# A change to a kernel

A Trainium2 kernel in raw Bass. Each change is traced through the code before it is run; then its result is given, and at the end why.

## The reference

~~~python
import numpy as np
import jax
import jax.numpy as jnp
def _softmax(x, axis=-1):
    return jax.nn.softmax(x, axis=axis)
def _gelu(x):
    return jax.nn.gelu(x, approximate=True)
def _silu(x):
    return jax.nn.silu(x)
def _sigmoid(x):
    return jax.nn.sigmoid(x)
def _layernorm(x, axis=-1, eps=1e-05):
    m = jnp.mean(x, axis=axis, keepdims=True)
    v = jnp.var(x, axis=axis, keepdims=True)
    return (x - m) / jnp.sqrt(v + eps)
def _scatter_add(tgt, idx, src, axis=0):
    return tgt.at[idx].add(src)
def _segment_sum(src, seg, n):
    return jax.ops.segment_sum(src, seg, n)
kernel_name = 'mk_adj_preln_d1_adj_r2_48ab88'
def setup_inputs(seed: int=0):
    np.random.seed(seed)
    _w = jnp.asarray
    def _rec_inputs():
        import jax
        import jax.numpy as jnp
        _gk = jax.random.key(seed)
        x = -0.0005207 + 1.001 * jax.random.normal(jax.random.fold_in(_gk, 1), (8192, 128), jnp.float32)
        _w = (1.0 + jnp.arange(8192, dtype=jnp.float32)) ** (-0.5)
        _w = _w / _w.mean()
        _pij = jnp.clip(0.00195312 * _w[:, None] * _w[None, :], 0.0, 1.0)
        _a = jax.random.uniform(jax.random.fold_in(_gk, 2), (8192, 8192)) < _pij
        adj = _a.astype(jnp.int32)
        return (x, adj)
    x, adj = _rec_inputs()
    def _L0_gnn_setup():
        import jax, jax.numpy as jnp
        import numpy as np
        ALPHA = 0.2
        NEG_INF = -9000000000000000.0
        key = jax.random.key(seed)
        k1, k2, k3, k4 = jax.random.split(key, 4)
        N, F_in, F_out = (4096, 128, 128)
        x = jax.random.normal(k1, (N, F_in), dtype=jnp.float32)
        adj = jax.random.randint(k2, (N, N), 0, 2, dtype=jnp.int32)
        W = jax.random.normal(k3, (F_in, F_out), dtype=jnp.float32) * (1.0 / np.sqrt(F_in))
        a = jax.random.normal(k4, (2 * F_out, 1), dtype=jnp.float32) * 0.05
        return {'x': x, 'adj': adj, 'W': W, 'a': a}
    _L0_gnn_all = _L0_gnn_setup()
    _L0_gnn_in = {k: v for k, v in _L0_gnn_all.items() if k in ('W', 'a')}
    del _L0_gnn_all
    return {'x': x, 'adj': adj, 'L0_gnn_W': _L0_gnn_in['W'], 'L0_gnn_a': _L0_gnn_in['a']}
def reference(x, adj, L0_gnn_W, L0_gnn_a):
    import jax
    import jax.numpy as jnp
    def _L0_gnn_ref(x, adj, W, a):
        import jax, jax.numpy as jnp
        import numpy as np
        ALPHA = 0.2
        NEG_INF = -9000000000000000.0
        h = x @ W
        F_out = h.shape[1]
        a1 = a[:F_out, 0]
        a2 = a[F_out:, 0]
        s1 = h @ a1
        s2 = h @ a2
        e = jax.nn.leaky_relu(s1[:, None] + s2[None, :], negative_slope=ALPHA)
        scores = jnp.where(adj > 0, e, NEG_INF)
        attention = jax.nn.softmax(scores, axis=1)
        h_prime = attention @ h
        return jax.nn.elu(h_prime)
    h = jnp.maximum(_layernorm(x, axis=-1), 0.0)
    x = x + _L0_gnn_ref(h, adj, L0_gnn_W, L0_gnn_a)
    return x
_drawn_inputs = setup_inputs
def setup_inputs(seed=0):
    import zlib
    import numpy as np
    out = dict(_drawn_inputs(seed))
    spreads = {}
    factors = {}
    for name, (base, spread) in spreads.items():
        noise = np.random.default_rng([zlib.crc32(name.encode()), seed]).standard_normal(out[name].shape)
        drawn = base * np.exp(spread * noise) if base else spread * noise
        out[name] = jnp.asarray(drawn.astype(out[name].dtype))
    for name, factor in factors.items():
        out[name] = (out[name] * factor).astype(out[name].dtype)
    return out
~~~

## The kernel

This version passes the check below. Parts that the changes do not touch are left out, as marked.

~~~python
import concourse.bass as bass
from concourse import mybir
from contextlib import ExitStack
dt = mybir.dt
ALU = mybir.AluOpType
ACT = mybir.ActivationFunctionType
AX = mybir.AxisListType
ALPHA = 0.2
EPS = 1e-5
TWO, SIGN = 0x40, 0x80
EDGE = TWO | SIGN
TWO4, SIGN4 = TWO * 0x01010101, SIGN * 0x01010101
FP16_TOP = 32768.0
def build(nc, x, adj, W, a, out):
    N, F = x.shape
    P = 128
    NB = N // P
    NQ = 4
    QC = N // NQ
    NH = 2
    CC = QC // NH
    NS = 4
    NT = CC // 128
    NK = 4
    NJ = NH * NT * NK
    NI = NB // 2
    CH = 2 * NH
    R = F + 1
    UW = 2 * R + 6
    CW = CC // 4
    G = NJ // NK
    XP = 4
    GP = G // XP
    f32, f16, u32 = dt.float32, dt.float16, dt.uint32
    x_tiles = x.rearrange("(n l m r) f -> n m l r f", l=4, m=32, r=2)
    x_quarters = x.rearrange("(g i p m) f -> g p i m f", g=NQ, p=P, m=GP)
    out_tiles = out.rearrange("(n l m r) f -> n m l r f", l=4, m=32, r=2)
    adj_view = adj.rearrange("(n l s e r) (g c) -> g r s n e l c", l=4, s=NS, e=8, r=2, g=NQ)
    ctx = ExitStack()
    with ctx:
# ... lines 41 to 44 left out
        def sem(name):
            return ctx.enter_context(nc.semaphore(name))
        raw = sb("raw", [P, CH * NS * CC], dt.int32)
        edge = sb("edge", [P, NH, NS * CC], dt.uint8)
        code = sb("code", [P, NH, NS * CC], dt.int8)
        minus = sb("minus", [P, NH, NS * CW], u32)
        plus = sb("plus", [P, NH, NS * CW], u32)
        uv = sb("uv", [P, NJ, 2 * UW], f16)
        s2row = sb("s2row", [P, QC], f32)
        s1bias = sb("s1bias", [P, NB, NS], f32)
        s1_now = sb("s1_now", [P, 2, NS], f32)
        a_plus = sb("a_plus", [P, NB], f32)
        a_now = sb("a_now", [P, 2], f32)
        a_minus = sb("a_minus", [P, NB], f32)
        h_bound = sb("h_bound", [P, 1], f32)
        mean_h = sb("mean_h", [P, F], f32)
# ... lines 61 to 67 left out
        w_sb = sb("w_sb", [P, F], f32)
# ... lines 69 to 72 left out
        s1col = sb("s1col", [P, NB], f32)
        small = sb("small", [P, 20], f32)
        hn_t_high = sb("hn_t_high", [P, G // 2, NK * P], f32)
        bexp = sb("bexp", [P, 2, NJ], f32)
        bscaled = sb("bscaled", [P, 2, NJ], f32)
        uv_more = sb("uv_more", [P, 2, NK, F], f32)
        zmax = sb("zmax", [P, 2, NB], f32)
        hn = sb("hn", [P, 4, NQ, F], f32)
        slot_words = NS * CC
        raw_slot = [raw[:, q * slot_words:(q + 1) * slot_words].rearrange("p (s c) -> p s c", s=NS)
# ... lines 83 to 86 left out
        x_sb = uv_flat[:, 0:2 * NB * F].bitcast(f32).rearrange("p (i g m f) -> p i g m f", i=XP, g=NQ, f=F)
        low_start = 3 * NJ // 4 * 2 * UW
        hn_t_low = uv_flat[:, low_start:low_start + N].bitcast(f32).rearrange("p (m n) -> p m n", n=NK * P)
        hn_t = [hn_t_low[:, m, :] for m in range(G // 2)] + [hn_t_high[:, m, :] for m in range(G // 2)]
        hn_t_parts = [t[:, GP * i:GP * (i + 1), :] for t in (hn_t_low, hn_t_high[:, :, :]) for i in range(2)]
        ring2 = [t[:, :, :].rearrange("p i c -> p (i c)")[:, 0:NK * F].rearrange("p (k f) -> p k f", f=F)
                 for t in (scaled_plus, both)]
        uv32 = [[hn[:, 0, :, :], hn[:, 1, :, :]], [hn[:, 2, :, :], hn[:, 3, :, :]], ring2,
                [uv_more[:, w, :, :] for w in range(2)]]
        UVR = len(uv32)
        fallback, y, ymin, yexp, positive, xres, result = [
            hn[:, i // 2, 2 * (i % 2):2 * (i % 2) + 2, :] for i in range(7)]
        early = uv_flat[:, low_start - N:low_start].bitcast(f32)
# ... lines 100 to 107 stand in the diff
        s2_turned = uv_flat[:, 0:2 * NJ * 32].bitcast(f32).rearrange("p (j a) -> p j a", a=32)
        edge_words = [edge[:, h, :].bitcast(u32) for h in range(NH)]
        code_words = [code[:, h, :].bitcast(u32) for h in range(NH)]
        acc_plus = [bank(f"acc_plus{i}") for i in range(2)]
# ... lines 112 to 123 stand in the diff
        adj_landed = [sem(f"adj_landed{q}") for q in range(CH)]
        adj_landed_pool = [sem(f"adj_landed_pool{q}") for q in range(CH)]
        ident_ready = sem("ident_ready")
        ones_ready = sem("ones_ready")
        weights_step = sem("weights_step")
# ... lines 129 to 140 stand in the diff
        evac_act = sem("evac_act")
        s1_mm = sem("s1_mm")
        s1_transposed = sem("s1_transposed")
        s1_spread_mm = sem("s1_spread_mm")
        s1bias_ready = sem("s1bias_ready")
        s2_mm = sem("s2_mm")
        s2_copied = sem("s2_copied")
        s1col_ready = sem("s1col_ready")
        zmax_ready = sem("zmax_ready")
        minus_one = sem("minus_one")
        s2_step = sem("s2_step")
        s2max_ready = sem("s2max_ready")
        bexp_ready = sem("bexp_ready")
        aexp_ready = sem("aexp_ready")
        mean_step = sem("mean_step")
# ... lines 156 to 172 left out
        masks_ready = sem("masks_ready")
        chunk_summed = sem("chunk_summed")
        pair_factors = sem("pair_factors")
        plus_scaled = sem("plus_scaled")
        both_added = sem("both_added")
        sums_ready = sem("sums_ready")
        finish_step = sem("finish_step")
        elu_exp = sem("elu_exp")
        xres_landed = sem("xres_landed")
        result_ready = sem("result_ready")
# ... lines 183 to 190 stand in the diff
        def half(n, q):
            return q // 2 if isinstance(n, int) and n == 0 else q % NH
        def load_first(eng, q):
            for s in range(NS):
                for g in range(NQ):
                    eng.dma_start(raw_slot[q][32 * g:32 * g + 32, s, :],
                                  adj_view[g, q % 2, s, 0, :, :, CC * (q // 2):CC * (q // 2 + 1)])\
                        .then_inc(adj_landed[q], 16)
        def load_rows(eng, n, q, landed):
            for s in range(2):
                for g in (0, 2, 1, 3):
                    eng.dma_start(raw_rows[q][32 * g:32 * g + 32, s, :],
                                  adj_view[g, q // 2, 2 * (q % 2) + s, n, :, :, :]).then_inc(landed, 16)
        def load_x(eng, i, quarters, landed):
            for g in quarters:
                eng.dma_start(x_sb[:, i, g, :, :], x_quarters[g, :, i, :, :])\
                    .then_inc(landed, 16)
        def by_set(gr):
            return hn_t_parts[gr // GP].rearrange("f t (k n) -> f k t n", k=NK)[:, gr % GP, :, :]\
# ... lines 210 to 217 stand in the diff
            eng.wait_ge(hn_act, gr + 1 - pool_groups(gr))
            if pool_groups(gr):
                eng.wait_ge(hn_pool, pool_groups(gr))
        def evacs_dve(gr):
            return len([g for g in DVE_EVACS if g <= gr])
        def wait_evacuated(eng, gr):
            if evacs_dve(gr):
                eng.wait_ge(evac_dve, evacs_dve(gr))
            if gr + 1 > evacs_dve(gr):
                eng.wait_ge(evac_act, gr + 1 - evacs_dve(gr))
        def lows_dve(gr):
            return len([g for g in LOW_DVE if g <= gr])
# ... lines 230 to 236 left out
        def low_part(eng, gr, w):
            lo = uv[:, NK * gr:NK * gr + NK, UW * w + R:UW * w + R + F]
            hi = uv[:, NK * gr:NK * gr + NK, UW * w:UW * w + F]
            return eng.tensor_tensor(lo, uv32[gr % UVR][w], hi, ALU.subtract)
        @block.sync
        def _(sp):
            for g in range(NQ):
                load_x(sp, 0, (g,), x_started[g])
            sp.dma_start(w_sb[:, :], W).then_inc(w_landed, 16)
            for i in range(2):
                sp.dma_start(a_sb[:, i:i + 1], a[i * F:(i + 1) * F, :]).then_inc(w_landed, 16)
            for i in range(1, XP):
                load_x(sp, i, range(NQ), x_landed[i])
# ... lines 250 to 265 left out
            sp.wait_ge(result_ready, NI)
            sp.dma_start(out_tiles[NI - 1, :, :, :, :], result[:, :, :]).then_inc(result_stored, 16)
            sp.wait_ge(result_stored, 16 * NI)
        @block.gpsimd
        def _(pool):
            pool.memset(ident[:, :], 0.0).then_inc(ident_ready, 1)
            pool.wait_ge(ident_ready, 1)
            pool.affine_select(out=ident[:, :], in_=ident[:, :], compare_op=ALU.not_equal, fill=1.0,
                               base=0, pattern=[[-1, P]], channel_multiplier=1).then_inc(ident_ready, 1)
            pool.wait_ge(ident_ready, 2)
# ... lines 276 to 293 stand in the diff
            def den_lows(h):
                pool.wait_ge(den_high, h + 1)
                pool.tensor_tensor(den_columns(h, R + F), den_values(h), den_columns(h, F), ALU.subtract)\
                    .then_inc(den_low, 1)
            for gr in range(G):
                if gr % NT == 0:
                    den_lows(gr // NT)
                for w in range(1 if gr in LOW_DVE else 2):
                    pool.wait_ge(high_ready, 2 * gr + w + 1)
                    low_part(pool, gr, w).then_inc(low_pool, 1)
# ... lines 304 to 307 left out
        def _(act):
# ... lines 309 to 320 left out
            def fetch_s1(n, par):
                act.activation(s1_now[:, par:par + 1, :], s1bias[:, bass.ds(2 * n + par, 1), :], ACT.Copy)\
                    .then_inc(s1_fetched, 1)
            def chunk(n, q):
                signs(n, q, range(NS))
            def s1bias_at(n, q, s):
                b = 2 * n + parity(n, q)
                return s1bias[:, bass.ds(b, 1), s:s + 1].rearrange("p b s -> p (b s)")
            def scale_plus(pair, par):
                first = isinstance(pair, int) and pair == 0
                act.wait_ge(chunk_summed, CH * pair + (3 + par if first else NH * par + NH))
                act.wait_ge(pair_factors, pair + 1)
                act.activation(scaled_plus[:, par, :], acc_plus[par][:, 0:2 * R], ACT.Copy,
# ... lines 334 to 340 left out
            def root(i):
                part = slice(i * NB // XP, (i + 1) * NB // XP)
                act.wait_ge(var_ready, i + 1)
                act.activation(ln[:, 2, part], ln[:, 1, part], ACT.Sqrt).then_inc(root_ready, 1)
            def normalise(gr):
                act.wait_ge(rstd_ready, gr // GP + 1)
                if gr >= 4:
                    act.wait_ge(turned, gr - 3)
                for g in range(NQ):
                    b = NQ * gr + g
                    ins = act.activation(hn[:, gr % 4, g, :], x_sb[:, gr // GP, g, gr % GP, :], ACT.Identity,
                                         scale=ln[:, 7, b:b + 1], bias=ln[:, 3, b:b + 1])
                ins.then_inc(hn_act, 1)
            def evacuate(gr):
                act.wait_ge(turned, gr + 1)
                act.activation(by_set(gr), by_node(work[gr % 4]), ACT.Relu,
                               accum_out=colsum[:, gr:gr + 1]).then_inc(evac_act, 1)
            def s2_rows(i):
                act.wait_ge(s2_turned_parts, i + 1)
                act.activation(s2row[:, 512 * i:512 * (i + 1)].rearrange("p (m b k) -> p m k b", k=NK, b=32),
                               s2_ps[i % 2][:, :].rearrange("p (m k b) -> p m k b", k=NK, b=32),
                               ACT.Copy).then_inc(s2_copied, 1)
            def spread_wa():
                act.wait_ge(pe_weights, 3)
                act.activation(wa_rep[:, :, :], misc_ps[:, 128:130].rearrange("p (i o) -> p i o", o=1)
                               .to_broadcast([P, 2, 32]), ACT.Copy).then_inc(wa_ready, 1)
# ... lines 367 to 371 left out
            evacuate(0)
            evacuate(1)
            normalise(4)
            evacuate(2)
            normalise(5)
            evacuate(3)
            root(2)
            evacuate(4)
            normalise(8)
            evacuate(5)
            evacuate(6)
            normalise(9)
            root(3)
            evacuate(7)
# ... lines 386 to 392 stand in the diff
            act.activation(small[:, 3:4], small[:, 2:3], ACT.Sqrt, scale=float(F)).then_inc(bound_root, 1)
            act.wait_ge(minus_one, 1)
            act.activation(small[:, 11:12], small[:, 7:8], ACT.Exp)
            evacuate(14)
            s2_rows(1)
            act.wait_ge(s1bias_ready, 1)
            act.wait_ge(s2_copied, 2)
            signs(0, 0, (0, 1, 2, 3))
            def den_highs(h):
# ... lines 402 to 408 stand in the diff
                ins.then_inc(s1col_ready, 1)
            def row_factors():
                act.wait_ge(s1col_ready, 1)
                for i in range(2):
                    act.activation(zmax[:, i, :], s1col[:, :], ACT.Relu, scale=(2 * i - 1) * (1.0 - ALPHA),
                                   bias=small[:, 18 + i:19 + i]).then_inc(zmax_ready, 1)
                act.wait_ge(zmax_ready, 2)
                act.activation(a_plus[:, :], zmax[:, 0, :], ACT.Exp, scale=-1.0).then_inc(aexp_ready, 1)
                act.activation(a_minus[:, :], zmax[:, 1, :], ACT.Exp, scale=-1.0).then_inc(aexp_ready, 1)
            def high_parts(gr):
                for w in range(2):
                    act.wait_ge(uv32_ready, 2 * gr + w + 1)
                    act.activation(uv[:, NK * gr:NK * gr + NK, UW * w:UW * w + F],
                                   uv32[gr % UVR][w], ACT.Copy).then_inc(high_ready, 1)
            act.wait_ge(s2_turned_parts, XP)
            act.wait_ge(s2_step, 2)
            act.activation(bexp[:, 0, :], s2_turned[:, :, 0], ACT.Exp, bias=small[:, 16:17]).then_inc(bexp_ready, 1)
            act.activation(bexp[:, 1, :], s2_turned[:, :, 0], ACT.Exp, bias=small[:, 17:18],
                           scale=ALPHA).then_inc(bexp_ready, 1)
            act.wait_ge(weights_step, 6)
            act.wait_ge(bexp_ready, 2)
            act.activation(bscaled[:, :, :], bexp[:, :, :], ACT.Copy, scale=small[:, 8:9]).then_inc(bscaled_ready, 1)
# ... lines 431 to 438 stand in the diff
            signs(0, 1, (1,))
            high_parts(2)
            signs(0, 1, (2, 3))
            high_parts(3)
            high_parts(4)
            signs(0, 2, (0,))
            high_parts(5)
            signs(0, 2, (1, 2))
            high_parts(6)
# ... lines 448 to 491 left out
            act.wait_ge(plus_scaled, NB - 2)
            fetch_factors(NI - 1)
            scale_plus(NI - 1, 0)
            scale_plus(NI - 1, 1)
            elu_exponential(NI - 1)
        @block.vector
        def _(dve):
            dve.memset(ones[:, :], 1.0).then_inc(ones_ready, 1)
            dve.memset(small[:, 7:8], -1.0).then_inc(minus_one, 1)
# ... lines 501 to 550 stand in the diff
                for gr in groups:
                    dve.wait_ge(turned, gr + 1)
                    dve.tensor_scalar(by_set(gr), by_node(work[gr % 4]), 0.0, None, ALU.max, ALU.add,
                                      accum_out=colsum[:, gr:gr + 1]).then_inc(evac_dve, 1)
            def weights():
                dve.wait_ge(w_landed, 48)
                dve.tensor_tensor(w_sq, w_sb[:, :], w_sb[:, :], ALU.mult).then_inc(weights_step, 1)
                dve.wait_ge(pe_weights, 1)
                dve.tensor_copy(w_t, misc_ps[:, 0:F]).then_inc(weights_step, 1)
            def weights_largest():
                dve.wait_ge(pe_weights, 3)
                dve.reduce_max(small[:, 2:3], misc_ps[:, 256:256 + F], AX.X).then_inc(weights_step, 1)
            def bound():
                dve.wait_ge(bound_root, 1)
                dve.tensor_scalar(h_bound[:, :], small[:, 3:4], 1e-30, None, ALU.max).then_inc(weights_step, 1)
                dve.wait_ge(weights_step, 4)
                dve.reciprocal(small[:, 6:7], h_bound[:, :]).then_inc(weights_step, 1)
                dve.wait_ge(weights_step, 5)
# ... lines 569 to 587 stand in the diff
            def s2_shifts():
                dve.wait_ge(max_mm, 1)
                dve.reduce_max(small[:, 1:2], max_ps, AX.X).then_inc(s2max_ready, 1)
                dve.wait_ge(s2max_ready, 1)
                dve.wait_ge(minus_one, 5)
                dve.tensor_scalar(small[:, 16:20], small[:, 12:16], small[:, 1:2], None, ALU.mult).then_inc(s2_step, 1)
            def s2_turn(i):
                dve.wait_ge(s2_mm, i + 1)
                if i == 0:
                    wait_normalised(dve, GP - 1)
                dve.transpose(s2_turned[:, 16 * i:16 * (i + 1), :].rearrange("p (t k) a -> p t k a", k=NK),
                              s2_ps[i % 2][:, :].rearrange("p (t k b) -> p t k b", b=32, k=NK))\
                    .then_inc(s2_turned_parts, 1)
            def first_edges(q):
                dve.wait_ge(adj_landed[q], 256)
                if q >= 2:
                    dve.wait_ge(code_ready, q - 1)
                dve.tensor_scalar(edge[:, q % 2, :], raw_slot[q].rearrange("p s c -> p (s c)"),
                                  0.0, float(EDGE), ALU.is_gt, ALU.mult).then_inc(edge_dve, 1)
            def edges(n, par):
                for s2 in range(2):
# ... lines 609 to 615 left out
                    dve.tensor_scalar(edge[:, :, 2 * s2 * CC:(2 * s2 + 2) * CC].rearrange("p h (s c) -> p s h c", c=CC),
                                      raw_rows[q].rearrange("p s (h c) -> p s h c", c=CC),
                                      0.0, float(EDGE), ALU.is_gt, ALU.mult).then_inc(edge_dve, 1)
            def codes(n, q):
# ... lines 620 to 622 left out
                dve.wait_ge(signs_ready, NS * c + NS)
                dve.scalar_tensor_tensor(code_words[slot], code_words[slot], TWO4, edge_words[slot],
                                         ALU.bitwise_xor, ALU.bitwise_and).then_inc(code_ready, 1)
            def masks(n, q, first=False):
                c = CH * n + q
                slot = q % 2
                dve.wait_ge(code_ready, c + 1)
                if not first:
                    dve.wait_ge(chunk_summed, c - 1)
                dve.transpose(plus[:, slot, :].rearrange("p (t s a) -> p s t a", s=NS, a=32),
                              code_words[slot].rearrange("p (s t b) -> p s t b", s=NS, b=32))\
                    .then_inc(code_turned, 1)
                dve.wait_ge(code_turned, c + 1)
                dve.tensor_scalar(minus[:, slot, :], plus[:, slot, :], SIGN4, 1,
                                  ALU.bitwise_and, ALU.logical_shift_right).then_inc(masks_ready, 1)
            def chunk(n, q):
                codes(n, q)
                masks(n, q)
            def add_minus(b, par):
                dve.wait_ge(plus_scaled, b + 1)
                dve.scalar_tensor_tensor(both[:, par, :], acc_minus[par][:, 0:2 * R], a_minus[:, bass.ds(b, 1)],
                                         scaled_plus[:, par, :], ALU.mult, ALU.add).then_inc(both_added, 1)
                dve.wait_ge(both_added, b + 1)
                dve.tensor_tensor(sums[:, par, :], both[:, par, 0:R], both[:, par, R:2 * R],
                                  ALU.add).then_inc(sums_ready, 1)
            def finish(pair, first=False):
                base = FINISH_STEPS * pair
                if not first:
                    dve.wait_ge(result_ready, pair)
                dve.wait_ge(sums_ready, 2 * pair + 2)
                dve.tensor_scalar(empty[:, :], sums[:, :, F], 0.0, None, ALU.is_equal).then_inc(finish_step, 1)
                dve.scalar_tensor_tensor(den[:, :], sums[:, :, F], 0.0, sums[:, :, F],
                                         ALU.is_equal, ALU.add).then_inc(finish_step, 1)
                dve.wait_ge(finish_step, base + 2)
                dve.reciprocal(rden[:, :], den[:, :]).then_inc(finish_step, 1)
                for par in range(2):
                    dve.tensor_scalar(fallback[:, par, :], mean_h[:, :], empty[:, par:par + 1], None,
                                      ALU.mult).then_inc(finish_step, 1)
                dve.wait_ge(finish_step, base + 3)
                dve.tensor_scalar(rscale[:, :], rden[:, :], h_bound[:, :], None, ALU.mult).then_inc(finish_step, 1)
                dve.wait_ge(finish_step, base + 6)
                for par in range(2):
                    ins = dve.scalar_tensor_tensor(y[:, par, :], sums[:, par, 0:F], rscale[:, par:par + 1],
                                                   fallback[:, par, :], ALU.mult, ALU.add)
                ins.then_inc(finish_step, 1)
                dve.wait_ge(finish_step, base + 7)
                dve.tensor_scalar(ymin[:, :, :], y[:, :, :], 0.0, None, ALU.min).then_inc(finish_step, 1)
            def put_result(pair, first=False):
                base = FINISH_STEPS * pair
                dve.wait_ge(xres_landed, 16 * pair + 16)
                dve.scalar_tensor_tensor(positive[:, :, :], y[:, :, :], 0.0, xres[:, :, :],
                                         ALU.max, ALU.add).then_inc(finish_step, 1)
                dve.wait_ge(finish_step, base + 9)
                dve.wait_ge(elu_exp, pair + 1)
                if not first:
                    dve.wait_ge(result_stored, 16 * pair)
                dve.scalar_tensor_tensor(result[:, :, :], yexp[:, :, :], -1.0, positive[:, :, :],
                                         ALU.add, ALU.add).then_inc(result_ready, 1)
            def column_means():
                wait_evacuated(dve, G - 1)
                dve.reduce_sum(colmean[:, :], colsum[:, :], AX.X).then_inc(mean_step, 1)
                dve.wait_ge(mean_step, 1)
                dve.tensor_scalar(colmean_rep, ones[:, :], colmean[:, :], 1.0 / N,
                                  ALU.mult, ALU.mult).then_inc(mean_step, 1)
            variances(0)
            inverse_roots(0)
            weights()
            for i in range(1, XP):
# ... lines 691 to 712 stand in the diff
                    dve.wait_ge(low_pool, lows_pool(gr - UVR))
                    dve.wait_ge(low_dve, lows_dve(gr - UVR))
                h4 = work[gr % HB][:, :].rearrange("p (k f) -> p k f", k=NK)
                for w in range(2):
                    factor = bscaled[:, w, NK * gr:NK * gr + NK].rearrange("p (k o) -> p k o", o=1)\
                        .to_broadcast([P, NK, F])
                    dve.tensor_tensor(uv32[gr % UVR][w], h4, factor, ALU.mult).then_inc(uv32_ready, 1)
            def low(gr):
                dve.wait_ge(high_ready, 2 * gr + 2)
                low_part(dve, gr, 1).then_inc(low_dve, 1)
            codes(0, 0)
# ... lines 724 to 747 stand in the diff
            scaled_factors(8)
            codes(0, 2)
            scaled_factors(9)
# ... lines 751 to 764 stand in the diff
            dve.wait_ge(aexp_ready, 2)
            add_minus(0, 0)
            add_minus(1, 1)
            def iteration(n, first=False):
                if not first:
                    edges(n, 0)
                    chunk(n, 0)
                chunk(n, 1)
                edges(n, 1)
                chunk(n, 2)
                if not first:
                    add_minus(2 * n - 1, 1)
                finish(n - 1, first=first)
                chunk(n, 3)
                put_result(n - 1, first=first)
                add_minus(2 * n, 0)
            iteration(1, first=True)
            with dve.Fori(2, NI) as n:
                iteration(n)
            add_minus(NB - 1, 1)
# ... lines 785 to 787 left out
        def _(pe):
            pe.wait_ge(w_landed, 48)
            pe.wait_ge(ident_ready, 2)
            pe.transpose(misc_ps[:, 0:F], w_sb[:, :], ident[:, :]).then_inc(pe_weights, 1)
            pe.wait_ge(weights_step, 2)
            pe.matmul(misc_ps[:, 256:256 + F], ones[:, :], w_sq, start=True, stop=True)\
                .then_inc(pe_weights, 1)
            pe.matmul(misc_ps[:, 128:130], w_t, a_sb[:, :], start=True, stop=True).then_inc(pe_weights, 1)
            def quarters_of(i):
                part = hn_t_low if i < 2 else hn_t_high[:, :, :]
                sets = part.rearrange("f m (k g b) -> f g (m k) b", k=NK, g=NQ)
                nodes = part.rearrange("f m (k g b) -> f g m b k", k=NK, g=NQ)
                first = GP * (i % 2)
                return sets[:, :, NK * first:NK * (first + GP), :], nodes[:, :, first:first + GP, :, :]
            def s2_along(i):
                wait_evacuated(pe, GP * i + GP - 1)
                if i >= 2:
                    pe.wait_ge(s2_copied, i - 1)
                    pe.wait_ge(s2_turned_parts, i - 1)
                for g in range(NQ):
                    ins = pe.matmul(s2_ps[i % 2][32 * g:32 * g + 32, :], wa_rep[:, 1, :],
# ... lines 809 to 826 stand in the diff
                pe.wait_ge(s1bias_ready, 1)
                pe.matmul(max_ps, small[:, 0:1].to_broadcast([P, P]), ident[:, :], start=True, stop=True)\
                    .then_inc(max_mm, 1)
            def h_group(gr):
                if gr >= HB:
                    pe.wait_ge(uv32_ready, 2 * (gr - HB) + 2)
                for k in range(NK):
                    ins = pe.matmul(work[gr % HB][:, P * k:P * (k + 1)], hn_t[gr][:, P * k:P * (k + 1)],
                                    w_sb[:, :], start=True, stop=True)
                ins.then_inc(h_mm, 1)
            for gr in range(G):
                wait_normalised(pe, gr)
                if gr >= 4:
                    wait_evacuated(pe, gr - 4)
                for k in range(NQ):
                    ins = pe.transpose(work[gr % 4][:, P * k:P * (k + 1)], hn[:, gr % 4, k, :], ident[:, :])
                ins.then_inc(turned, 1)
# ... lines 844 to 865 stand in the diff
                      for i in range(2)]
            def products(par, slot, gr):
                for k in range(NK):
                    j = NK * gr + k
                    ends = dict(start=(j == 0), stop=(j == NJ - 1))
                    pe.matmul(acc_plus[par][:, 0:2 * R], plus8[slot][:, gr % NT, k, :], uv[:, j, 0:2 * R], **ends)
                    ins = pe.matmul(acc_minus[par][:, 0:2 * R], minus8[slot][:, gr % NT, k, :],
                                    uv[:, j, UW:UW + 2 * R], **ends)
                return ins
            def chunk(n, q):
                pe.wait_ge(masks_ready, CH * n + q + 1)
                pe.ldweights(uv[:, 0, 0:P], tile_position=(0, 0))
                for t in range(NT):
                    ins = products(q // NH, q % 2, NT * (q % NH) + t)
                ins.then_inc(chunk_summed, 1)
            pe.wait_ge(s2_copied, XP)
            BEHIND = 4
            def first_products(par, gr):
                pe.wait_ge(low_pool, lows_pool(gr))
                pe.wait_ge(low_dve, lows_dve(gr))
                if gr % NT == 0:
                    pe.wait_ge(den_low, gr // NT + 1)
                    pe.wait_ge(masks_ready, 2 * (gr // NT) + par + 1)
                ins = products(par, par, gr)
                if gr % NT == NT - 1:
                    ins.then_inc(chunk_summed, 1)
            for first in range(0, G, NT):
                for gr in range(first, first + BEHIND):
# ... lines 894 to 907 stand in the diff
                    first_products(0, gr)
                    first_products(1, gr - BEHIND)
                for gr in range(first + NT - BEHIND, first + NT):
                    first_products(1, gr)
            with pe.Fori(1, NI) as n:
                for q in range(CH):
                    if q % NH == 0:
                        pe.wait_ge(both_added, 2 * n + q // NH - 1)
                    chunk(n, q)
# ... lines 917 to 932 left out
~~~

## The check

Each version is built for the chip and then run in the instruction-level simulator with its race detector on. The run must end, and the outputs must be finite and agree with the reference within bounds. A version can fail by a data race, a semaphore race, a deadlock, NaN or inf, wrong values, a read of memory that it has not written, or a refusal by the build. The simulator fills memory that was never written with NaN and refuses most reads of bytes that still belong to an earlier tile.

## Change 1, to the kernel above

~~~diff
--- before.py
+++ after.py
@@ -100,8 +100,8 @@
         sel = early[:, 0:NQ * P].rearrange("p (g q a) -> p g q a", g=NQ, q=NQ)
         ln = early[:, NQ * P:NQ * P + 8 * NB].rearrange("p (i b) -> p i b", b=NB)
         stats = early[:, NQ * P + 8 * NB:NQ * P + 14 * NB].rearrange("p (b i) -> p b i", i=6)
-        s1_turned = early[:, NQ * P + 14 * NB:NQ * P + 22 * NB].rearrange("p (t a) -> p t a", a=32)
-        later = NQ * P + 22 * NB
+        s1_turned = early[:, NQ * P + 14 * NB:NQ * P + (14 + 8 * XP) * NB].rearrange("p (t a) -> p t a", a=32)
+        later = NQ * P + (14 + 8 * XP) * NB
         w_t, w_sq, colmean_rep, ones = [early[:, later + P * i:later + P * (i + 1)] for i in range(4)]
         sums = uv_more[:, :, :, :].rearrange("p w k f -> p (w k f)")[:, 0:2 * R]\
             .rearrange("p (i c) -> p i c", c=R)
@@ -112,12 +112,12 @@
         acc_minus = [bank(f"acc_minus{i}") for i in range(2)]
         work = [bank(f"work{i}") for i in range(4)]
         s2_ps = [acc_plus[0], acc_minus[0]]
-        s1_ps = [acc_plus[1]] + [work[3]] * (XP - 1)
+        s1_ps = [acc_plus[1], acc_plus[1], acc_minus[1], acc_plus[1]]
         misc_ps = acc_minus[1]
-        mean_ps = work[3][:, 0:F]
+        mean_ps = acc_minus[1][:, 0:F]
         max_ps = acc_minus[1][:, F:2 * F]
-        s1b_ps = [bank_[:, 512 - NS * NB:512] for bank_ in [acc_minus[1]] + [work[3]] * (XP - 1)]
-        HB = 3
+        s1b_ps = acc_minus[1][:, 512 - NS * NB:512]
+        HB = 4
         x_started = [sem(f"x_started{g}") for g in range(NQ)]
         x_landed = {i: sem(f"x_landed{i}") for i in range(1, XP)}
         w_landed = sem("w_landed")
@@ -129,12 +129,10 @@
         pe_weights = sem("pe_weights")
         bound_root = sem("bound_root")
         stats_step = sem("stats_step")
-        stats_taken = sem("stats_taken")
         wa_ready = sem("wa_ready")
         var_ready = sem("var_ready")
         root_ready = sem("root_ready")
         hn_act = sem("hn_act")
-        scaled = sem("scaled")
         hn_pool = sem("hn_pool")
         turned = sem("turned")
         evac_dve = sem("evac_dve")
@@ -183,8 +181,8 @@
         result_stored = sem("result_stored")
         FINISH_STEPS = 9
         POOL_GROUPS = (2, 3, 6, 7, 10, 11, 14, 15)
-        DVE_EVACS = (9, 11, 13, 15)
-        LOW_DVE = (0, 2, 4, 14)
+        DVE_EVACS = (9, 10, 11, 13, 15)
+        LOW_DVE = (0, 9, 11, 13, 14, 15)
         block = ctx.enter_context(nc.Block())
         def parity(n, q):
             return q % 2 if isinstance(n, int) and n == 0 else q // NH
@@ -210,8 +208,8 @@
                 .rearrange("f t (g b) -> f t g b", g=NQ)
         def by_node(bank_):
             return bank_[:, :].rearrange("f (g t b) -> f t g b", g=NQ, t=NK)
-        def by_quarter(row, i):
-            return row.rearrange("p (g t) -> p g t", g=NQ)[:, :, NK * XP * i:NK * XP * (i + 1)]
+        def by_quarter(row, parts):
+            return row.rearrange("p (g t) -> p g t", g=NQ)[:, :, NK * XP * parts[0]:NK * XP * (parts[-1] + 1)]
         def pool_groups(gr):
             return len([g for g in POOL_GROUPS if g <= gr])
         def wait_normalised(eng, gr):
@@ -276,18 +274,15 @@
             for g in range(NQ):
                 for q in range(NQ):
                     pool.tensor_copy(sel[:, g, q, :], ident[:, 32 * g:32 * g + 32]).then_inc(ident_ready, 1)
-            for i, gr in enumerate(POOL_GROUPS):
-                def along(row):
-                    return ln[:, row, NQ * gr:NQ * gr + NQ].rearrange("p (g o) -> p g o", o=1)\
-                        .to_broadcast([P, NQ, F])
+            for gr in POOL_GROUPS:
                 pool.wait_ge(rstd_ready, gr // GP + 1)
                 if gr >= 4:
                     pool.wait_ge(turned, gr - 3)
-                pool.tensor_tensor(hn[:, gr % 4, :, :], x_sb[:, gr // GP, :, gr % GP, :], along(7), ALU.mult)\
-                    .then_inc(scaled, 1)
-                pool.wait_ge(scaled, i + 1)
-                pool.tensor_tensor(hn[:, gr % 4, :, :], hn[:, gr % 4, :, :], along(3), ALU.add)\
-                    .then_inc(hn_pool, 1)
+                for g in range(NQ):
+                    b = NQ * gr + g
+                    ins = pool.tensor_scalar(hn[:, gr % 4, g, :], x_sb[:, gr // GP, g, gr % GP, :], ln[:, 7, b:b + 1],
+                                             ln[:, 3, b:b + 1], ALU.mult, ALU.add)
+                ins.then_inc(hn_pool, 1)
             def refill(n, q):
                 pool.wait_ge(edge_dve, CH * n + q - CH + 1)
                 load_rows(pool, n, q, adj_landed_pool[q])
@@ -386,7 +381,6 @@
             evacuate(8)
             normalise(12)
             normalise(13)
-            evacuate(10)
             s2_rows(0)
             evacuate(12)
             act.wait_ge(weights_step, 3)
@@ -402,7 +396,7 @@
                 act.wait_ge(bexp_ready, 3)
                 act.activation(den_columns(h, F), den_values(h), ACT.Copy).then_inc(den_high, 1)
             def s1_columns():
-                act.wait_ge(s1bias_ready, XP)
+                act.wait_ge(s1bias_ready, 2)
                 for s in range(NS):
                     rows = slice(32 * s, 32 * s + 32)
                     ins = act.activation(s1col[rows, :], s1bias[rows, :, s], ACT.Copy)
@@ -431,8 +425,8 @@
             s2_rows(2)
             act.wait_ge(bscaled_ready, 1)
             act.activation(bexp[:, :, :], bexp[:, :, :], ACT.Copy, scale=FP16_TOP).then_inc(bexp_ready, 1)
+            s2_rows(3)
             high_parts(0)
-            s2_rows(3)
             den_highs(0)
             signs(0, 1, (0,))
             high_parts(1)
@@ -501,50 +495,38 @@
             for i, factor in enumerate((-1.0, -ALPHA, ALPHA - 1.0, 1.0 - ALPHA)):
                 dve.memset(small[:, 12 + i:13 + i], factor).then_inc(minus_one, 1)
             step = [0]
-            stats_done = [0] * XP
-            def more_stats(i, count):
-                if i == XP:
-                    return
-                for k in range(stats_done[i], min(stats_done[i] + count, NQ * GP)):
-                    g, m = (k // GP, GP * i + k % GP) if i == 0 else (k % NQ, GP * i + k // NQ)
-                    if i == 0 and k % GP == 0:
-                        dve.wait_ge(x_started[g], 16)
-                    elif i and k == 0:
-                        dve.wait_ge(x_landed[i], 16 * NQ)
-                    dve.bn_stats(stats[:, NQ * m + g, :], x_sb[:, i, g, m % GP, :]).then_inc(stats_taken, 1)
-                    stats_done[i] = k + 1
-            def between(ins, i, count):
+            def after(ins):
                 step[0] += 1
                 ins.then_inc(stats_step, 1)
-                if i:
-                    more_stats(i + 1, count)
                 dve.wait_ge(stats_step, step[0])
             def variances(i):
                 part = slice(i * NB // XP, (i + 1) * NB // XP)
-                more_stats(i, NQ * GP)
+                if i:
+                    dve.wait_ge(x_landed[i], 16 * NQ)
+                for g in range(NQ):
+                    if i == 0:
+                        dve.wait_ge(x_started[g], 16)
+                    for m in range(GP):
+                        ins = dve.bn_stats(stats[:, NQ * (GP * i + m) + g, :], x_sb[:, i, g, m, :])
+                after(ins)
                 mean_e, m2_e = stats[:, part, 1], stats[:, part, 2]
                 mean_o, m2_o = stats[:, part, 4], stats[:, part, 5]
-                if i:
-                    more_stats(i + 1, 1)
-                dve.wait_ge(stats_taken, NQ * GP * (i + 1))
                 dve.tensor_tensor(ln[:, 4, part], mean_e, mean_o, ALU.subtract)
                 dve.scalar_tensor_tensor(ln[:, 5, part], m2_e, F * EPS, m2_o, ALU.add, ALU.add)
-                between(dve.tensor_tensor(ln[:, 0, part], mean_e, mean_o, ALU.add), i, 1)
-                between(dve.scalar_tensor_tensor(ln[:, 6, part], ln[:, 4, part], 0.25, ln[:, 4, part],
-                                                 ALU.mult, ALU.mult), i, 1)
+                after(dve.tensor_tensor(ln[:, 0, part], mean_e, mean_o, ALU.add))
+                after(dve.scalar_tensor_tensor(ln[:, 6, part], ln[:, 4, part], 0.25, ln[:, 4, part],
+                                                 ALU.mult, ALU.mult))
                 dve.scalar_tensor_tensor(ln[:, 1, part], ln[:, 5, part], 1.0 / F, ln[:, 6, part],
                                          ALU.mult, ALU.add).then_inc(var_ready, 1)
-                if i:
-                    more_stats(i + 1, 3)
             def inverse_roots(i):
                 part = slice(i * NB // XP, (i + 1) * NB // XP)
                 dve.wait_ge(root_ready, i + 1)
-                between(dve.reciprocal(ln[:, 3, part], ln[:, 2, part]), i, 1)
-                between(dve.tensor_tensor(ln[:, 4, part], ln[:, 3, part], ln[:, 3, part], ALU.mult), i, 1)
-                between(dve.scalar_tensor_tensor(ln[:, 5, part], ln[:, 4, part], -0.5, ln[:, 1, part],
-                                                 ALU.mult, ALU.mult), i, 1)
-                between(dve.scalar_tensor_tensor(ln[:, 7, part], ln[:, 5, part], 1.5, ln[:, 3, part],
-                                                 ALU.add, ALU.mult), i, 1)
+                after(dve.reciprocal(ln[:, 3, part], ln[:, 2, part]))
+                after(dve.tensor_tensor(ln[:, 4, part], ln[:, 3, part], ln[:, 3, part], ALU.mult))
+                after(dve.scalar_tensor_tensor(ln[:, 5, part], ln[:, 4, part], -0.5, ln[:, 1, part],
+                                                 ALU.mult, ALU.mult))
+                after(dve.scalar_tensor_tensor(ln[:, 7, part], ln[:, 5, part], 1.5, ln[:, 3, part],
+                                                 ALU.add, ALU.mult))
                 dve.scalar_tensor_tensor(ln[:, 3, part], ln[:, 0, part], -0.5, ln[:, 7, part],
                                          ALU.mult, ALU.mult).then_inc(rstd_ready, 1)
             def evacuate(groups):
@@ -569,19 +551,17 @@
                 dve.tensor_scalar(small[:, 8:9], small[:, 6:7], FP16_TOP, None, ALU.mult).then_inc(weights_step, 1)
             def s1_turn(i):
                 dve.wait_ge(s1_mm, i + 1)
-                if i:
-                    dve.wait_ge(s1_spread_mm, i)
                 for n in range(2):
                     for r in range(2):
                         rows = s1_ps[i][:, :].rearrange("p (n l s e r) -> p n r s e l", n=2, l=4, s=NS, r=2)
-                        t = 2 * NS * n + NS * r
+                        t = 4 * NS * i + 2 * NS * n + NS * r
                         ins = dve.transpose(s1_turned[:, t:t + NS, :].rearrange("p s (e l) -> p s e l", l=4),
                                             rows[:, n, r, :, :, :])
                 ins.then_inc(s1_transposed, 1)
-            def s1_copy(i):
-                dve.wait_ge(s1_spread_mm, i + 1)
-                dve.tensor_copy(by_quarter(s1bias[:, :, :].rearrange("p b s -> p (b s)"), i),
-                                by_quarter(s1b_ps[i], i)).then_inc(s1bias_ready, 1)
+            def s1_copy(parts):
+                dve.wait_ge(s1_spread_mm, 2 if parts[0] else 1)
+                dve.tensor_copy(by_quarter(s1bias[:, :, :].rearrange("p b s -> p (b s)"), parts),
+                                by_quarter(s1b_ps, parts)).then_inc(s1bias_ready, 1)
             def s2_largest():
                 dve.wait_ge(s2_turned_parts, XP)
                 dve.reduce_max(small[:, 0:1], s2_turned[:, :, 0], AX.X).then_inc(s2_step, 1)
@@ -691,22 +671,22 @@
                 variances(i)
                 inverse_roots(i)
             evacuate((9,))
+            evacuate((10,))
             s2_turn(0)
-            first_edges(0)
             evacuate((11,))
+            s1_turn(0)
             weights_largest()
             evacuate((13,))
-            s1_turn(0)
             s2_turn(1)
             evacuate((15,))
-            s1_copy(0)
+            s1_copy((0,))
+            bound()
             s2_turn(2)
-            bound()
             column_means()
             s2_turn(3)
             s2_largest()
+            first_edges(0)
             s2_shifts()
-            first_edges(1)
             def scaled_factors(gr):
                 dve.wait_ge(h_mm, gr + 1)
                 if gr >= UVR:
@@ -724,24 +704,21 @@
             dve.wait_ge(bscaled_ready, 1)
             scaled_factors(0)
             masks(0, 0, first=True)
+            s1_turn(1)
+            low(0)
             scaled_factors(1)
-            low(0)
-            s1_turn(1)
+            s1_turn(2)
             scaled_factors(2)
-            low(2)
-            s1_copy(1)
+            first_edges(1)
+            s1_turn(3)
             scaled_factors(3)
-            s1_turn(2)
             codes(0, 1)
-            s1_copy(2)
+            s1_copy((1, 2, 3))
             scaled_factors(4)
-            s1_turn(3)
-            low(4)
-            s1_copy(3)
             scaled_factors(5)
-            masks(0, 1, first=True)
             dve.wait_ge(mean_mm, 1)
             dve.tensor_copy(mean_h[:, :], mean_ps).then_inc(mean_step, 1)
+            masks(0, 1, first=True)
             scaled_factors(6)
             first_edges(2)
             scaled_factors(7)
@@ -751,14 +728,18 @@
             masks(0, 2)
             first_edges(3)
             scaled_factors(10)
+            low(9)
             scaled_factors(11)
             scaled_factors(12)
+            low(11)
             codes(0, 3)
             scaled_factors(13)
             masks(0, 3)
             scaled_factors(14)
+            low(13)
             scaled_factors(15)
             low(14)
+            low(15)
             edges(1, 0)
             codes(1, 0)
             masks(1, 0)
@@ -809,18 +790,20 @@
                                     quarters_of(i)[0][:, g, :, :], start=True, stop=True)
                 ins.then_inc(s2_mm, 1)
             def s1_along(i):
-                if i:
-                    pe.wait_ge(s1bias_ready, i)
+                if i == 2:
+                    pe.wait_ge(s2max_ready, 1)
+                elif i:
+                    pe.wait_ge(s1_transposed, i - i // 3)
                 for g in range(NQ):
                     ins = pe.matmul(s1_ps[i][32 * g:32 * g + 32, :], wa_rep[:, 0, :],
                                     quarters_of(i)[1][:, g, :, :, :], start=True, stop=True)
                 ins.then_inc(s1_mm, 1)
-            def s1_spread(i):
-                pe.wait_ge(s1_transposed, i + 1)
+            def s1_spread(parts):
+                pe.wait_ge(s1_transposed, parts[-1] + 1)
                 pe.wait_ge(ident_ready, 2 + NQ * NQ)
                 for g in range(NQ):
-                    ins = pe.matmul(by_quarter(s1b_ps[i], i)[:, g, :], sel[:, g, :, :].rearrange("p q a -> p (q a)"),
-                                    s1_turned[:, :, 0], start=True, stop=True)
+                    ins = pe.matmul(by_quarter(s1b_ps, parts)[:, g, :], sel[:, g, :, :].rearrange("p q a -> p (q a)"),
+                                    s1_turned[:, 4 * NS * parts[0]:4 * NS * (parts[-1] + 1), 0], start=True, stop=True)
                 ins.then_inc(s1_spread_mm, 1)
             def largest_spread():
                 pe.wait_ge(s2_step, 1)
@@ -844,22 +827,22 @@
                 if gr == 7:
                     pe.wait_ge(wa_ready, 1)
                     s2_along(0)
-                if gr == 10:
-                    s1_along(0)
                 if gr == 11:
                     s2_along(1)
+                    s1_along(0)
                 if gr == 13:
                     pe.wait_ge(weights_step, 3)
-                    s1_spread(0)
+                    s1_spread((0,))
                 if gr == 15:
                     s2_along(2)
             s2_along(3)
             h_group(0)
             largest_spread()
             h_group(1)
+            s1_along(1)
             h_group(2)
-            s1_along(1)
-            pe.wait_ge(s2max_ready, 1)
+            s1_along(2)
+            h_group(3)
             plus8 = [plus[:, i, :].bitcast(dt.float8e4).rearrange("p (t i k) -> p t k i", t=NT, k=NK)
                      for i in range(2)]
             minus8 = [minus[:, i, :].bitcast(dt.float8e4).rearrange("p (t i k) -> p t k i", t=NT, k=NK)
@@ -894,14 +877,15 @@
                     if gr + HB < G:
                         h_group(gr + HB)
                     first_products(0, gr)
-                    if gr < XP - 1:
-                        s1_spread(gr + 1)
-                    if gr < XP - 2:
-                        s1_along(gr + 2)
+                    if gr == 0:
+                        s1_along(3)
+                    if gr == 2:
+                        s1_spread((1, 2, 3))
                 if first == 0:
                     pe.wait_ge(mean_step, 2)
-                    pe.wait_ge(s1bias_ready, XP)
+                    pe.wait_ge(s1bias_ready, 2)
                     pe.matmul(mean_ps, colmean_rep, w_sb[:, :], start=True, stop=True).then_inc(mean_mm, 1)
+                    pe.wait_ge(mean_step, 3)
                 for gr in range(first + BEHIND, first + NT):
                     if gr + HB < G:
                         h_group(gr + HB)
~~~

### Trace

1. The hunks in order.
- Overlay: `s1_turned` grows from 8·NB to 32·NB words, so `later` moves.
- PSUM map: `s1_ps`, `mean_ps` and `s1b_ps` leave `work[3]` for `acc_plus[1]`/`acc_minus[1]`, and `HB` becomes 4.
- `stats_taken` and `scaled` go.
- `DVE_EVACS` gains 10; `LOW_DVE` becomes (0, 9, 11, 13, 14, 15).
- `by_quarter` takes parts.
- Pool normalises with four `tensor_scalar`.
- ACT loses `evacuate(10)`, waits `s1bias_ready` 2, and runs `s2_rows(3)` before `high_parts(0)`.
- DVE statistics lose their interleaving, `s1_turn`/`s1_copy` are rewritten, and the DVE order changes.
- PE: new waits in `s1_along`, a merged `s1_spread`, new positions, and a wait for `mean_step` 3.

2. Sizes. N=8192, NB=64, CC=1024, NT=8, NJ=64, G=16, GP=4, R=129, UW=264. `early` holds 4096 f32 words. `sel` is 0–512, `ln` 512–1024, `stats` 1024–1408, `s1_turned` 1408–3456, and the four P-wide pieces 3456–3968. This fits. `s1_turned` has 64 rows; the last write has t=48+8+4=60, rows 60–63. In bounds.

3. Is `early` overwritten by `uv` too soon? It starts at f16 column 17152 of `uv_flat`. Groups 8 to 11 cover it, so the first `high_parts` there is group 8, behind `scaled_factors(8)` and `h_mm` 9. `h_group(8)` is issued at gr=4, after both spreads and the mean matmul, and matmuls complete in program order. The `den_highs(1)` position is left out. With HB=4, `h_group(7)` now precedes the mean matmul, so `h_mm` 8 alone no longer covers `colmean_rep`. However, DVE runs `dve.wait_ge(mean_mm, 1)` before `scaled_factors(6)`, so anything behind `high_parts(6)` or later is still ordered.

4. Statistics. Each of `variances` and `inverse_roots` waits after every result that the next instruction reads: `after(ins)` covers the bn_stats, then `ln[0]`, then `ln[6]`. `ln[4]` and `ln[5]` are issued before the waited `ln[0]`. Part 0 waits `x_started[g]` for each g, the others `x_landed[i]`. No read runs ahead of its data.

5. Pool. `x*ln7 + ln3`, with two fp32 [P,1] scalars from SBUF, has the same dtype twice and no PSUM. Each core works its own partitions in order, and no instruction reads another's output. The increment on the fourth covers the group, and hn slot gr%4 waits `turned` gr-3. The dropped `scaled` wait guarded an in-place second pass that no longer exists.

6. Evacuations. DVE order is 9, 10, 11, 13, 15; ACT does 0–8, 12, 14. At PE gr=14 `wait_evacuated(10)` asks for dve 2 and act 9: groups 9, 10 and 0–8. At gr=15 it is dve 3, act 9. `s2_along(3)` asks dve 5, act 11. All counts name the right groups.

7. Does the early phase lock? DVE `s1_turn(0)` after `evacuate((11,))` needs `s1_mm` 1, from PE gr=11, whose `s2_along(1)` needs only groups up to 7. PE gr=13 needs `weights_step` 3 and `s1_transposed` 1, both before `evacuate((13,))` on DVE. `s1_copy((0,))` needs `s1_spread_mm` 1 from gr=13. `bound()` needs ACT's root, behind `evacuate(12)` and `s2_rows(0)`. `s2_turn(3)` needs `s2_mm` 4, thus `evacuate(14)` and `s2_rows(1)`, which need only `s2_turn(1)`. Everything advances.

8. PSUM reuse of `acc_plus[1]`. `s1_along(1)` waits `s1_transposed` 1. `s1_along(3)` waits 3-3//3=2, which is `s1_turn(1)`, the last reader. `first_products(1, 0)` comes after `s1_spread((1,2,3))`, which waited for 4. Ordered.

9. PSUM reuse of `acc_minus[1]`. `s1_along(2)` overwrites the whole bank, including the part-0 spread and `max_ps`. It waits `s2max_ready` 1. That reduction reads `max_ps`, and `s1_copy((0,))` was ahead of it; `largest_spread` had also waited `s1bias_ready` 1. The spread for 1–3 waits `s1_transposed` 4, past `s1_turn(2)`. The mean matmul waits `s1bias_ready` 2, and `pe.wait_ge(mean_step, 3)` holds the par-1 products until `mean_h` is copied. No two engines meet in the bank, and no open accumulation lives there: the open groups are in `acc_plus[0]` and `acc_minus[0]`.

10. Shapes of the merged spread. The output is columns 16:64 of each g, 48 wide; the moving operand is `s1_turned[:, 16:64, 0]`, also 48. Part 0 gives 16 and 16. The parts follow t=16i, matching the columns. `s1_copy` reads only those just written. Blocks 0 to 3 come from part 0, which suffices for ACT's early signs; `s1_columns` waits 2.

11. `work[3]` for `h_group(3)`: its last reader was `evacuate((15,))`, covered by `s2_along(3)`. Later groups wait `uv32_ready` 2(gr-4)+2, the scaling that read the bank. The removed standalone `s2max_ready` wait is now in `s1_along(2)`, before any product; `s2_copied` 4 also protects the two s2 banks.

12. Middle phase on DVE. `low(0)` needs `high_ready` 2, which follows `s2_rows(3)`; that needs only `s2_turned_parts` 4. `s1_turn(1)` and `s1_turn(2)` need PE work before the products. `s1_turn(3)` needs `first_products(0, 0)`: low(0), pool's half, den_low 1, masks_ready 1, all earlier. `s1_copy((1, 2, 3))` needs PE gr=2, so `high_parts(2)`, fed by `scaled_factors(2)`. The `mean_mm` wait needs gr=3, fed by `scaled_factors(3)`. `masks(0, 1)` follows, and its consumer is gr=4, later. If pool refills wait for `edge_dve` 2 before its lows, `first_edges(1)` still comes after only scalings 0–2, which need no pool low.

13. Late phase. `scaled_factors(13)` needs lows of 9: `low(9)` is earlier. `scaled_factors(15)` needs lows of 11 (`lows_dve` 3): `low(11)` is earlier. `h_mm` 14 needs products(0,8), with `masks(0, 2)` before; `h_mm` 15 needs `low(9)`; `h_mm` 16 needs group 10 from pool. `low(13)` needs `high_parts(13)`, fed by scaling 13. Increments come in the order 0, 9, 11, 13, 14, 15, as `lows_dve` counts. `masks(0, 3)` needs `chunk_summed` 2, from the first half. The ACT order there is left out.

14. Ring slots: `scaled_plus`, `both` and `uv_more` are reused after `chunk_summed` 3, which needs the lows of group 15. That holds with 14 and 15 on DVE.

15. Weighing. No fault follows from the printed lines. The riskiest new access is `s1_along(2)` over all of `acc_minus[1]`, closed by `pe.wait_ge(s2max_ready, 1)`; next is the mean in the same bank, closed by `pe.wait_ge(mean_step, 3)`. What remains uncertain is the hidden ACT order. The forecast is a pass.

Verdict before the run: it passes the check (chance of passing: 87 in 100).

### Result

The version passed the check. It also gave the right result on a Trainium2 chip.

## Why change 1 passed

A near version produced NaN or inf:

~~~text
NonfiniteError: uv has 125 nan elements, 0.3785125968992248%
~~~

From that version to this one:

~~~diff
--- before.py
+++ after.py
@@ -739,6 +739,6 @@
             low(13)
             scaled_factors(15)
+            low(14)
             low(15)
-            low(14)
             edges(1, 0)
             codes(1, 0)
~~~

`low_dve` is a bare count. PE waits `pe.wait_ge(low_dve, lows_dve(gr))`, and `lows_dve(gr)` counts the members of `LOW_DVE = (0, 9, 11, 13, 14, 15)` up to `gr`. This identifies groups only if DVE issues its lows in ascending order. The passing version does: 0, 9, 11, 13, 14, 15.

For group 14 PE wants 5. In the near version the fifth increment came from `low(15)`, so PE could read group 14 before `low(14)` had written its w=1 low columns. The rule comes from the code.

The message fits. 125 / 0.003785125968992248 is 33024 = 128 × 258, one `uv[:, j, UW:UW + 2 * R]` operand. Group 14 spans f16 columns 29568 to 31680 of `uv_flat`, inside `hn_t_low` (25344 to 33536), so the unwritten part likely held old fp32 words read as f16. Of 128 × 128 such halves, half are low halves; roughly half of those belong to nonzero ReLU outputs, and 1 in 32 has an all-ones exponent: about 128, close to 125. The message names only `uv`; group 14 is inferred from the differing lines.

The second large risk, reuse of `acc_minus[1]`, is held by `pe.wait_ge(s2max_ready, 1)` and `pe.wait_ge(mean_step, 3)`.

The trace in hindsight. The forecast was right. Step 13 decided it: "Increments come in the order 0, 9, 11, 13, 14, 15, as `lows_dve` counts", which is exactly the property the near version breaks. Step 15 nevertheless ranked the `acc_minus[1]` reuse as riskiest. Steps 3 and 13 rested partly on left-out ACT lines and said so. Step 12 guessed with "If pool refills wait", and the `lows_pool` body is not printed either. The pass settles these doubts for this build: the hidden ACT order neither deadlocks nor overwrites `early` too soon.

To carry over. When work on several groups signals one counting semaphore and the waiter derives its count from a list of groups, check that the issuing engine runs the groups in the list's order, whenever the list or the calls change.
